# A change to a kernel

A Trainium2 kernel in raw Bass. Each change is traced through the code before it is run; then its result is given, and at the end why.

## The inputs

From the reference program:

~~~python
kernel_name = 'mk_seq_preln_d1_jaxref_r8_30298d'
_drawn_inputs = setup_inputs
def setup_inputs(seed: int=0):
    np.random.seed(seed)
    _w = jnp.asarray
    def _L0_attn_setup():
        import jax, jax.numpy as jnp
        import numpy as np
        D_MODEL = 128
        N_HEADS = 16
        D_HEAD = D_MODEL // N_HEADS
        B, L = (2, 256)
        key = jax.random.key(seed)
        ks = jax.random.split(key, 9)
        s = 1.0 / np.sqrt(D_MODEL)
        inp = {'x': jax.random.normal(ks[0], (B, L, D_MODEL), dtype=jnp.float32)}
        for i, name in enumerate(['wq', 'wk', 'wv', 'wo']):
            inp[name + '_w'] = jax.random.normal(ks[1 + 2 * i], (D_MODEL, D_MODEL), dtype=jnp.float32) * s
            inp[name + '_b'] = jax.random.normal(ks[2 + 2 * i], (D_MODEL,), dtype=jnp.float32) * 0.01
        return inp
    _L0_attn_in = _L0_attn_setup()
    def _L0_ffn_setup():
        import jax, jax.numpy as jnp
        import numpy as np
        NUM_EXPERTS = 8
        TOP_K = 2
        key = jax.random.key(seed)
        ks = jax.random.split(key, 6)
        B, S, D, H, E = (4, 128, 128, 256, NUM_EXPERTS)
        x = jax.random.normal(ks[0], (B, S, D), dtype=jnp.float32)
        Wg = jax.random.normal(ks[1], (D, E), dtype=jnp.float32) * 0.02
        W1 = jax.random.normal(ks[2], (E, D, H), dtype=jnp.float32) * 0.02
        b1 = jax.random.normal(ks[3], (E, H), dtype=jnp.float32) * 0.02
        W2 = jax.random.normal(ks[4], (E, H, D), dtype=jnp.float32) * 0.02
        b2 = jax.random.normal(ks[5], (E, D), dtype=jnp.float32) * 0.02
        return {'x': x, 'Wg': Wg, 'W1': W1, 'b1': b1, 'W2': W2, 'b2': b2}
    _L0_ffn_in = _L0_ffn_setup()
    _d = {'L0_attn_x': _L0_attn_in['x'], 'L0_attn_wq_w': _L0_attn_in['wq_w'], 'L0_attn_wq_b': _L0_attn_in['wq_b'], 'L0_attn_wk_w': _L0_attn_in['wk_w'], 'L0_attn_wk_b': _L0_attn_in['wk_b'], 'L0_attn_wv_w': _L0_attn_in['wv_w'], 'L0_attn_wv_b': _L0_attn_in['wv_b'], 'L0_attn_wo_w': _L0_attn_in['wo_w'], 'L0_attn_wo_b': _L0_attn_in['wo_b'], 'L0_ffn_Wg': _L0_ffn_in['Wg'], 'L0_ffn_W1': _L0_ffn_in['W1'], 'L0_ffn_b1': _L0_ffn_in['b1'], 'L0_ffn_W2': _L0_ffn_in['W2'], 'L0_ffn_b2': _L0_ffn_in['b2']}
    _x0 = _d['L0_attn_x']
    _d['L0_attn_x'] = jax.random.normal(jax.random.fold_in(jax.random.key(seed), 1), (8, 512, 128), dtype=_x0.dtype)
    del _x0
    return _d
def setup_inputs(seed=0):
    import zlib
    import numpy as np
    out = dict(_drawn_inputs(seed))
    spreads = {}
    factors = {'L0_attn_wq_b': 5.877,
     'L0_attn_wk_b': 8.0,
     'L0_attn_wv_b': 8.0,
     'L0_attn_wo_b': 200.0,
     'L0_ffn_Wg': 21.42,
     'L0_ffn_W1': 24.238,
     'L0_ffn_b1': 178.831,
     'L0_ffn_W2': 8.0,
     'L0_ffn_b2': 200.0}
    for name, (base, spread) in spreads.items():
        noise = np.random.default_rng([zlib.crc32(name.encode()), seed]).standard_normal(out[name].shape)
        drawn = base * np.exp(spread * noise) if base else spread * noise
        out[name] = jnp.asarray(drawn.astype(out[name].dtype))
    for name, factor in factors.items():
        out[name] = (out[name] * factor).astype(out[name].dtype)
    return out
~~~

## The kernel

This version passes the check below. Parts that the changes do not touch are left out, as marked.

~~~python
from contextlib import ExitStack
import concourse.bass as bass
from concourse import mybir
ALU = mybir.AluOpType
ACT = mybir.ActivationFunctionType
AX_X = mybir.AxisListType.X
F32 = mybir.dt.float32
BF16 = mybir.dt.bfloat16
I32 = mybir.dt.int32
U32 = mybir.dt.uint32
P = 128
HEADS = 16
DH = P // HEADS
EPS = 1e-5
def wait(eng, sem, value, most=None):
    if isinstance(value, int):
        value = value if most is None else min(value, most)
        if value <= 0:
            return
    eng.wait_ge(sem, value)
def tile_slots(stages, n_tiles):
    lags = [lag for lag, _ in stages]
    for s in range(min(lags), n_tiles + max(lags)):
        for lag, stage in stages:
            if 0 <= s - lag < n_tiles:
                stage(s - lag)
def preln_linear_attention_moe(nc, x, w_qkv, b_qkv, w_o, b_o, w_gate, w1, b1, w2, b2, out):
    B, L, D = x.shape
    E, _, H = w1.shape
    T = L // P
    N = B * T
    TOKENS = N * P
    HC = H // P
    OUTER = D * DH
    K = 2
    ROW = D + 2
    REGION = TOKENS + P
    PAD_BLOCK = E * REGION
    NOWHERE = K * TOKENS
    G = 16
    W = 4
    READ = 6
    STATE_AFTER = 7
    BLOCKS = (K * TOKENS + E * (P - 1)) // P
    RING = 4
    OUTER_RING = 3
    QKV_RING = 2 * T
    AHEAD = [range(0, T), range(T, 2 * T), range(2 * T, N)]
    assert D == P and T == 4 and H == HC * P
    with ExitStack() as ctx:
        def sb(name, shape, dt=F32):
            return ctx.enter_context(nc.sbuf_tensor(name, shape, dt))
        def sem(name):
            return ctx.enter_context(nc.semaphore(name))
        dispatched = nc.dram_tensor("dispatched", [PAD_BLOCK + P, ROW], F32, kind="Internal").ap()
        returned = nc.dram_tensor("returned", [K * TOKENS, D], F32, kind="Internal").ap()
        ident = sb("ident", [P, P])
        causal = sb("causal", [P, P])
        earlier = sb("earlier", [P, P], BF16)
# ... lines 60 to 80 left out
        eps = sb("eps", [P, 1])
        first_log = sb("first_log", [P, 1])
        log1 = sb("log1", [P, N])
        log2 = sb("log2", [P, N])
# ... lines 85 to 90 left out
        qT = sb("qT", [P, T, P])
        qkv = sb("qkv", [P, QKV_RING, 3 * D])
        outer = sb("outer", [P, OUTER_RING, OUTER])
        state = sb("state", [P, T, D])
        prod = sb("prod", [P, 2, OUTER])
        o_sb = sb("o_sb", [P, RING, D])
        oT = sb("oT", [P, RING, P])
        stats2 = sb("stats2", [P, N, 6])
        mv2 = sb("mv2", [P, N, 2])
        norm2 = sb("norm2", [P, N, 2])
        rows = sb("rows", [P, N, K, ROW])
        xn2T = sb("xn2T", [P, RING, P])
        gmax = sb("gmax", [P, T])
        shifted = sb("shifted", [P, T, E])
        expd = sb("expd", [P, T, E])
        gsum = sb("gsum", [P, T])
        grec = sb("grec", [P, T])
        top = sb("top", [P, T, E])
# ... lines 109 to 133 left out
        ps = ctx.enter_context(nc.psum_tensor("ps", [P, 8, 512], F32))
# ... lines 135 to 149 left out
        passed, fills, ident_done, masks_done, ids_done, consts = (
            sem("passed"), sem("fills"), sem("ident_done"), sem("masks_done"), sem("ids_done"), sem("consts"))
        x_in = [sem(f"x_in{b}") for b in range(B)]
        w_qkv_in, w_o_in, w_g_in, w_ffn = sem("w_qkv_in"), sem("w_o_in"), sem("w_g_in"), sem("w_ffn")
        bias_in, bias_step, bias_done = sem("bias_in"), sem("bias_step"), sem("bias_done")
        eps_done, first_done = sem("eps_done"), sem("first_done")
        stats_raw, stats_done, log1_done, rstd_done, norm_done = sem("stats_raw"), sem("stats_done"), sem("log1_done"), sem("rstd_done"), sem("norm_done")
        xn_done, T1_done, xnT_done = sem("xn_done"), sem("T1_done"), sem("xnT_done")
        qkv_mm, qkv_done, qT_mm, qT_done = sem("qkv_mm"), sem("qkv_done"), sem("qT_mm"), sem("qT_done")
        outer_done, run_done, kv_done, state_done = sem("outer_done"), sem("run_done"), sem("kv_done"), sem("state_done")
        prod_done, o_done, oT_mm, oT_done = sem("prod_done"), sem("o_done"), sem("oT_mm"), sem("oT_done")
        att_mm, x2_done = sem("att_mm"), sem("x2_done")
        stats2_raw, stats2_done, log2_done, rstd2_done, norm2_done = (
            sem("stats2_raw"), sem("stats2_done"), sem("log2_done"), sem("rstd2_done"), sem("norm2_done"))
        rows_done, T2_done, xn2T_done, lg_mm = sem("rows_done"), sem("T2_done"), sem("xn2T_done"), sem("lg_mm")
        gmax_done, shift_done, exp_done, gsum_done = sem("gmax_done"), sem("shift_done"), sem("exp_done"), sem("gsum_done")
        expert_done, grec_done, top_done, topi_done = sem("expert_done"), sem("grec_done"), sem("top_done"), sem("topi_done")
        chosen_done, pick_done, picked_done, before_done, place_mm = (
            sem("chosen_done"), sem("pick_done"), sem("picked_done"), sem("before_done"), sem("place_mm"))
        placeof_done, slot_done, dispatch_done = sem("placeof_done"), sem("slot_done"), sem("dispatch_done")
        cnt_mm, table_step, end_row_done, table_done, pads_done = sem("cnt_mm"), sem("table_step"), sem("end_row_done"), sem("table_done"), sem("pads_done")
# ... lines 171 to 176 left out
        stored = sem("stored")
        def tile(g):
            return x_sb[:, g * P:(g + 1) * P]
        def states(g):
            return (T - 1) * (g // T) + g % T if g >= 0 else 0
        def returns(t):
            return (BLOCKS - t - 1) // G + 1
        def batches(g):
            return (g + 1) // T if g >= 0 else 0
        def heads(ap):
            return ap.rearrange("p (h a) -> p h a", h=HEADS)
        def bcast(ap):
            return ap.partition_broadcast(P)
# ... lines 190 to 192 left out
        N_FILLS = 6
        N_CONSTS = 8
        block = ctx.enter_context(nc.Block())
        def apart(eng):
            eng.sem_inc(passed, 1)
        def read(engine, numbers, most):
            return nc.values_load_multi_w_load_instructions(
                numbers, engines=[engine], min_val=0, max_val=most,
                skip_runtime_bounds_check_because="the table's steps bound them")[1]
        @block.sync
        def _(sp):
            def load_x(b):
                return sp.dma_start(x_sb[:, b * T * D:(b + 1) * T * D].rearrange("p (t d) -> p t d", t=T), x_t[b])
# ... lines 206 to 228 left out
            def load_block(n):
                if n % READ == 0:
                    row_of.update(enumerate(read(mybir.EngineType.SP, row_at[0:1, n:min(n + READ, BLOCKS)], PAD_BLOCK), n))
                wait(sp, return_done[n % G], 16 * (n // G))
                sp.dma_start(xt[:, n % G, :], dispatched[bass.ds(row_of[n], P), :]).then_inc(xt_in[n % G], 16)
# ... lines 234 to 241 left out
        def _(pool):
# ... lines 243 to 249 left out
            pool.affine_select(out=hm, in_=hm, compare_op=ALU.is_ge, fill=0.0,
                               base=0, pattern=[[-DH, HEADS], [0, DH]], channel_multiplier=1).then_inc(masks_done, 1)
            pool.affine_select(out=earlier[:, :], in_=earlier[:, :], compare_op=ALU.is_ge, fill=0.0,
                               base=-1, pattern=[[1, P]], channel_multiplier=-1).then_inc(consts, 1)
            pool.wait_ge(masks_done, 2)
            pool.affine_select(out=hm, in_=hm, compare_op=ALU.is_ge, fill=0.0,
                               base=DH - 1, pattern=[[DH, HEADS], [0, DH]], channel_multiplier=-1).then_inc(masks_done, 1)
            pool.iota(expert_no[:, :], pattern=[[1, E]], base=0, channel_multiplier=0,
                      allow_small_or_imprecise_dtypes=True).then_inc(consts, 1)
            pool.iota(region_of[:, :], pattern=[[REGION, E]], base=0, channel_multiplier=0,
                      allow_small_or_imprecise_dtypes=True).then_inc(consts, 1)
            pool.iota(region_h[0:1, :], pattern=[[REGION, E]], base=0, channel_multiplier=0,
                      allow_small_or_imprecise_dtypes=True).then_inc(consts, 1)
            pool.iota(rows[:, :, :, D:ROW].bitcast(I32), pattern=[[P * K, N], [1, K], [0, ROW - D]], base=0,
                      channel_multiplier=K).then_inc(ids_done, 1)
            def outer_product(g):
                wait(pool, qkv_done, g + 1)
                wait(pool, run_done, g + 1 - OUTER_RING)
                k = heads(qkv[:, g % QKV_RING, D:2 * D]).unsqueeze(2).to_broadcast([P, HEADS, DH, DH])
                v = heads(qkv[:, g % QKV_RING, 2 * D:3 * D]).unsqueeze(3).to_broadcast([P, HEADS, DH, DH])
                pool.tensor_tensor(outer[:, g % OUTER_RING, :].rearrange("p (h b a) -> p h b a", h=HEADS, b=DH), k, v,
                                   ALU.mult).then_inc(outer_done, 1)
                if g == 0:
                    pool.iota(padding[:, D:ROW].bitcast(I32), pattern=[[0, ROW - D]], base=NOWHERE, channel_multiplier=0).then_inc(consts, 1)
                    pool.iota(block_no[:, :], pattern=[[1, BLOCKS]], base=0, channel_multiplier=0,
                              allow_small_or_imprecise_dtypes=True).then_inc(consts, 1)
                    pool.iota(block_row[:, :], pattern=[[P, BLOCKS]], base=0, channel_multiplier=0,
                              allow_small_or_imprecise_dtypes=True).then_inc(consts, 1)
                    pool.memset(one_row[:, :], 1.0).then_inc(consts, 1)
            def dispatch(g):
                wait(pool, slot_done, batches(g - g % T + T - 1))
                wait(pool, rows_done, g + 1)
                wait(pool, chosen_done, g + 1)
                apart(pool)
                for k in range(K):
                    pool.indirect_dma_start(
                        out=dispatched[:, :], out_offset=bass.IndirectOffsetOnAxis(ap=slot[:, g * K + k:g * K + k + 1], axis=0),
                        in_=rows[:, g, k, :], in_offset=None).then_inc(dispatch_done, 16)
            tile_slots([(16, dispatch), (0, outer_product)], N)
            def send_back(n):
                wait(pool, y_done, n + 1)
                apart(pool)
                pool.indirect_dma_start(
                    out=returned[:, :], out_offset=bass.IndirectOffsetOnAxis(ap=xt[:, n % G, D:D + 1].bitcast(I32), axis=0),
                    in_=y_sb[:, n % G, :], in_offset=None,
                    bounds_check=K * TOKENS - 1, oob_is_err=False).then_inc(return_done[n % G], 16)
            tile_slots([(0, send_back)], BLOCKS)
        @block.scalar
        def _(act):
# ... lines 299 to 303 left out
            act.preload_act_table_set("natural_log_exp_and_others")
            act.activation(first_log[:, :], eps[:, :], ACT.Ln).then_inc(first_done, 1)
            def deviation1(n):
                own = AHEAD[n]
                act.wait_ge(stats_done, own.stop)
                act.activation(log1[:, own.start:own.stop], mv[:, own.start:own.stop, 1], ACT.Ln, bias=eps[:, 0:1]).then_inc(log1_done, 1)
                act.wait_ge(log1_done, n + 1)
                act.activation(norm[:, own.start:own.stop, 0], log1[:, own.start:own.stop], ACT.Exp, scale=-0.5).then_inc(rstd_done, 1)
            def deviations_ahead(g):
                if g == 0 or g == 3:
                    deviation1(1 if g == 0 else 2)
            def variance_log2(g):
                wait(act, stats2_done, g + 1)
                act.activation(log2[:, g:g + 1], mv2[:, g, 1:2], ACT.Ln, bias=eps[:, 0:1]).then_inc(log2_done, 1)
            def scale2_out(g):
                wait(act, log2_done, g + 1)
                act.activation(norm2[:, g, 0:1], log2[:, g:g + 1], ACT.Exp, scale=-0.5).then_inc(rstd2_done, 1)
            def normalize(g):
                wait(act, norm_done, 1 + (g >= AHEAD[1].start) + (g >= AHEAD[2].start))
                wait(act, T1_done, g + 1 - RING)
                act.activation(xn[:, g % RING, :], tile(g), ACT.Identity, bias=norm[:, g, 1:2],
                               scale=norm[:, g, 0:1]).then_inc(xn_done, 1)
            def xnT_out(g):
                wait(act, T1_done, g + 1)
                wait(act, qkv_mm, g + 1 - RING)
                act.activation(xnT[:, g % RING, :], ps_T1, ACT.Identity).then_inc(xnT_done, 1)
            def qkv_out(g):
                old = g - QKV_RING
                wait(act, qkv_mm, g + 1)
                wait(act, outer_done, old + 1)
                wait(act, prod_done, old + 1)
                wait(act, kv_done, states(old - old % T + T - 1))
                act.activation(qkv[:, g % QKV_RING, :], ps_qkv, ACT.Identity).then_inc(qkv_done, 1)
            def exponentials(g):
                if g % T < T - 1:
                    return
                wait(act, shift_done, batches(g))
                wait(act, topi_done, g + 1 - T)
                wait(act, gsum_done, batches(g) - 1)
                act.activation(expd[:, :, :], shifted[:, :, :], ACT.Exp).then_inc(exp_done, 1)
            def rows_out(g):
                wait(act, norm2_done, g + 1)
                wait(act, x2_done, g + 1)
                act.activation(rows[:, g, :, 0:D], tile(g).unsqueeze(1).to_broadcast([P, K, D]), ACT.Identity,
                               bias=norm2[:, g, 1:2], scale=norm2[:, g, 0:1]).then_inc(rows_done, 1)
            def qT_out(g):
                if g % T == 0:
                    return
                wait(act, qT_mm, states(g))
                wait(act, oT_mm, g + 1 - T)
                act.activation(qT[:, g % T, :], ps_qT, ACT.Identity).then_inc(qT_done, 1)
            def oT_out(g):
                wait(act, oT_mm, g + 1)
                wait(act, att_mm, g + 1 - RING)
                act.activation(oT[:, g % RING, :], ps_oT, ACT.Identity).then_inc(oT_done, 1)
            def xn2T_out(g):
                wait(act, T2_done, g + 1)
                wait(act, lg_mm, g + 1 - RING)
                act.activation(xn2T[:, g % RING, :], ps_T2, ACT.Identity).then_inc(xn2T_done, 1)
            deviation1(0)
            tile_slots([(10, variance_log2), (12, exponentials), (10, scale2_out), (2, qkv_out), (11, xn2T_out), (1, xnT_out), (6, qT_out), (10, rows_out),
                        (0, normalize), (7, oT_out), (0, deviations_ahead)], N)
            act.wait_ge(table_done, 3)
            act.wait_ge(w_ffn, (3 + HC) * 16)
            bias_at = {}
            def bias_registers(n):
                if n % READ == 0:
                    bias_at.update(enumerate(read(mybir.EngineType.Activation, b1_at[0:1, n:min(n + READ, BLOCKS)], (E - 1) * HC), n))
            def xT_out(n):
                wait(act, TX_done, n + 1)
                wait(act, h_mm, n + 1 - W)
                act.activation(xT[:, n % W, :], ps_x[n % 2], ACT.Identity).then_inc(xT_done, 1)
            def hT_out(n):
                wait(act, h_mm, n + 1)
                wait(act, y_mm, n + 1 - W)
                for c in range(HC):
                    act.activation(hT[:, n % W, c, :], ps_h[n % 2][:, c * P:(c + 1) * P], ACT.Relu,
                                   bias=b1_col[:, bass.ds(bias_at[n] + c, 1)]).then_inc(hT_done, 1)
            tile_slots([(1, xT_out), (3, hT_out), (-3, bias_registers)], BLOCKS)
            for b in range(B):
# ... lines 384 to 386 left out
        def _(dve):
            dve.memset(bias_bc[:, :], 0.0).then_inc(bias_step, 1)
            dve.memset(eps[:, :], EPS).then_inc(eps_done, 1)
            dve.memset(ident[:, :], 0.0).then_inc(fills, 1)
            dve.memset(causal[:, :], 1.0).then_inc(fills, 1)
# ... lines 392 to 398 left out
            def mean1_out(b):
                own = range(b * T, (b + 1) * T)
                dve.wait_ge(x_in[b], 16)
                for g in own:
                    dve.bn_stats(stats[:, g, :], tile(g)).then_inc(stats_raw, 1)
                for g in own:
                    dve.wait_ge(stats_raw, g + 1)
                    dve.bn_aggr(mv[:, g, :], stats[:, g, :]).then_inc(stats_done, 1)
            def scale1_out(n):
                own = AHEAD[n]
                dve.wait_ge(rstd_done, n + 1)
                dve.scalar_tensor_tensor(out=norm[:, own.start:own.stop, 1], in0=mv[:, own.start:own.stop, 0], scalar=-1.0,
                                         in1=norm[:, own.start:own.stop, 0], op0=ALU.mult, op1=ALU.mult).then_inc(norm_done, 1)
            def scales_ahead(g):
                if g == 2:
                    scale1_out(2)
            def add_residual(g):
                wait(dve, att_mm, g + 1)
                dve.tensor_tensor(tile(g), ps_att, tile(g), ALU.add).then_inc(x2_done, 1)
            def stats2_out(g):
                wait(dve, x2_done, g + 1)
                apart(dve)
                dve.bn_stats(stats2[:, g, :], tile(g)).then_inc(stats2_raw, 1)
            def mean2_out(g):
                wait(dve, stats2_raw, g + 1)
                dve.bn_aggr(mv2[:, g, :], stats2[:, g, :]).then_inc(stats2_done, 1)
            def shift2_out(g):
                wait(dve, rstd2_done, g + 1)
                dve.tensor_scalar(norm2[:, g, 1:2], mv2[:, g, 0:1], -1.0, norm2[:, g, 0:1], ALU.mult, ALU.mult).then_inc(norm2_done, 1)
            def attend(g):
                wait(dve, run_done, g + 1)
                wait(dve, qkv_done, g + 1)
                wait(dve, o_done, g - 1)
                q = heads(qkv[:, g % QKV_RING, 0:D]).unsqueeze(2).to_broadcast([P, HEADS, DH, DH])
                run = ps_run[g % 2].rearrange("p u f -> p (u f)").rearrange("p (h b a) -> p h b a", h=HEADS, b=DH)
                dve.tensor_tensor(prod[:, g % 2, :].rearrange("p (h b a) -> p h b a", h=HEADS, b=DH), run, q,
                                  ALU.mult).then_inc(prod_done, 1)
            def state_out(g):
                if g % T == 0:
                    return
                wait(dve, kv_done, states(g))
                wait(dve, oT_mm, g + 1 - T)
                dve.tensor_tensor(state[:, g % T, :], ps_state, headmask[:, :], ALU.mult).then_inc(state_done, 1)
            def attend_sum(g):
                wait(dve, prod_done, g + 1)
                wait(dve, oT_mm, g + 1 - RING)
                dve.tensor_reduce(o_sb[:, g % RING, :], prod[:, g % 2, :].rearrange("p (f a) -> p f a", a=DH),
                                  AX_X, ALU.add).then_inc(o_done, 1)
            def over_e(ap):
                return ap[:, :].unsqueeze(2).to_broadcast([P, T, E])
            def softmax_start(g):
                if g % T < T - 1:
                    return
                wait(dve, lg_mm, g + 1)
                dve.tensor_reduce(gmax[:, :], ps_lg, AX_X, ALU.max).then_inc(gmax_done, 1)
                wait(dve, gmax_done, batches(g))
                dve.tensor_tensor(shifted[:, :, :], ps_lg, over_e(gmax), ALU.subtract).then_inc(shift_done, 1)
            def softmax_end(g):
                if g % T < T - 1:
                    return
                b = g // T
                wait(dve, exp_done, b + 1)
                for u in range(T):
                    dve.max(top[:, u, :], expd[:, u, :]).then_inc(top_done, 1)
                dve.tensor_reduce(gsum[:, :], expd[:, :, :], AX_X, ALU.add).then_inc(gsum_done, 1)
                for u in range(T):
                    wait(dve, top_done, T * b + u + 1)
                    apart(dve)
                    dve.max_index(top_i[:, u, :], top[:, u, :], expd[:, u, :]).then_inc(topi_done, 1)
                wait(dve, topi_done, g + 1)
                wait(dve, expert_done, 1)
                if g + STATE_AFTER < N:
                    wait(dve, kv_done, states(g + STATE_AFTER))
                dve.tensor_tensor(pick[:, :, :, :], top_i[:, :, 0:K].unsqueeze(3).to_broadcast([P, T, K, E]),
                                  ps_expert.unsqueeze(1).unsqueeze(1).to_broadcast([P, T, K, E]),
                                  ALU.is_equal).then_inc(pick_done, 1)
                wait(dve, gsum_done, b + 1)
                dve.reciprocal(grec[:, :], gsum[:, :]).then_inc(grec_done, 1)
                wait(dve, grec_done, b + 1)
                wait(dve, ids_done, 1)
                for u in range(T):
                    dve.tensor_scalar(rows[:, g + 1 - T + u, :, D + 1], top[:, u, 0:K], grec[:, u:u + 1], None,
                                      ALU.mult).then_inc(chosen_done, 1)
                wait(dve, pick_done, b + 1)
                with nc.allow_low_precision("zero or one is exact in bfloat16"):
                    dve.tensor_reduce(picked[:, b, 0:T, :], pick[:, :, :, :].rearrange("p t k e -> p t e k"),
                                      AX_X, ALU.add).then_inc(picked_done, 1)
                wait(dve, picked_done, b + 1)
                wait(dve, before_done, b + 1)
                with nc.allow_low_precision("whole numbers up to 64 are exact in bfloat16"):
                    dve.tensor_reduce(picked[:, b + 1, T, :], picked[:, b, :, :].rearrange("p t e -> p e t"),
                                      AX_X, ALU.add).then_inc(before_done, 1)
            def places(g):
                if g % T < T - 1:
                    return
                b = g // T
                wait(dve, place_mm, b + 1)
                dve.tensor_tensor(place_of[:, :, :, :], pick[:, :, :, :], ps_place.unsqueeze(2).to_broadcast([P, T, K, E]),
                                  ALU.mult).then_inc(placeof_done, 1)
                wait(dve, placeof_done, b + 1)
                with nc.allow_low_precision("a single term of each sum is not zero"):
                    dve.tensor_reduce(slot[:, b * T * K:(b + 1) * T * K].rearrange("p (t k) -> p t k", t=T), place_of[:, :, :, :],
                                      AX_X, ALU.add).then_inc(slot_done, 1)
# ... lines 502 to 514 left out
            scale1_out(1)
            for b in range(2, B):
                mean1_out(b)
            dve.wait_ge(masks_done, 3)
            dve.wait_ge(consts, 4)
            dve.tensor_copy(ps_expert, expert_no[:, :]).then_inc(expert_done, 1)
            tile_slots([(6, stats2_out), (6, mean2_out), (5, add_residual), (9, softmax_end), (1, attend_sum),
                        (8, softmax_start), (0, attend), (0, scales_ahead), (9, places), (6, shift2_out),
                        (2, state_out)], N)
            dve.wait_ge(consts, N_CONSTS)
            steps = 0
            def step(ins):
                nonlocal steps
                steps += 1
                ins.then_inc(table_step, 1)
                dve.wait_ge(table_step, steps)
# ... lines 531 to 536 left out
            dve.tensor_tensor(past[:, :, :], block_no[:, :].unsqueeze(2).to_broadcast([1, BLOCKS, E]),
                              end_block[:, :].unsqueeze(1).to_broadcast([1, BLOCKS, E]), ALU.is_ge).then_inc(table_step, 1)
            dve.tensor_scalar(jump[:, :], n_blocks[:, :], -float(P), float(REGION), ALU.mult, ALU.add).then_inc(table_step, 1)
            steps += 1
            dve.wait_ge(table_step, steps)
# ... lines 542 to 544 left out
            dve.tensor_tensor(skipped[:, :, :], past[:, :, :], jump[:, :].unsqueeze(1).to_broadcast([1, BLOCKS, E]),
                              ALU.mult).then_inc(table_step, 1)
            steps += 1
            dve.wait_ge(table_step, steps)
            dve.tensor_scalar(w1_at[:, :], expert_f[:, :], float(E - 1), float(H), ALU.min, ALU.mult).then_inc(table_done, 1)
            dve.tensor_scalar(b1_at[:, :], expert_f[:, :], float(E - 1), float(HC), ALU.min, ALU.mult).then_inc(table_done, 1)
            dve.tensor_scalar(w2_at[:, :], expert_f[:, :], float(E - 1), float(D), ALU.min, ALU.mult).then_inc(table_done, 1)
            steps += 1
            dve.wait_ge(table_step, steps)
            step(dve.tensor_reduce(row_f[:, :], skipped[:, :, :], AX_X, ALU.add))
            step(dve.tensor_tensor(row_f[:, :], row_f[:, :], block_row[:, :], ALU.add))
            dve.tensor_scalar(row_at[:, :], row_f[:, :], float(PAD_BLOCK), None, ALU.min).then_inc(table_done, 1)
            dve.wait_ge(table_done, 3)
            dve.wait_ge(w_ffn, (3 + HC) * 16)
            w1_from, b2_from = {}, {}
            def registers(n):
                if n % READ == 0:
                    last = min(n + READ, BLOCKS)
                    w1_from.update(enumerate(read(mybir.EngineType.DVE, w1_at[0:1, n:last], (E - 1) * H), n))
                    b2_from.update(enumerate(read(mybir.EngineType.DVE, w2_at[0:1, n:last], (E - 1) * D), n))
            def w1_out(n):
                wait(dve, h_mm, n + 1 - W)
                dve.tensor_copy(w1_of[:, n % W, :], w1_sb[:, bass.ds(w1_from[n], H)]).then_inc(w1_done, 1)
            def y_out(n):
                wait(dve, y_mm, n + 1)
                wait(dve, y_done, n - 1)
                dve.tensor_tensor(yb[:, n % 2, :], ps_y[n % 2], b2_bc[:, bass.ds(b2_from[n], D)], ALU.add).then_inc(yb_done, 1)
            def y_weighted(n):
                wait(dve, yb_done, n + 1)
                wait(dve, return_done[n % G], 16 * (n // G))
                dve.tensor_scalar(y_sb[:, n % G, :], yb[:, n % 2, :], xt[:, n % G, D + 1:D + 2], None, ALU.mult).then_inc(y_done, 1)
            tile_slots([(5, y_out), (6, y_weighted), (0, w1_out), (-3, registers)], BLOCKS)
            for b in range(B):
# ... lines 578 to 582 left out
                dve.tensor_tensor(x2_b, x2_b, y_b[:, :, 1, :], ALU.add).then_inc(both_added, 1)
        @block.tensor
        def _(pe):
            def transpose1(g):
                wait(pe, xn_done, g + 1)
                wait(pe, xnT_done, g)
                wait(pe, oT_done, g - 6)
                pe.transpose(ps_T1, xn[:, g % RING, :], ident[:, :]).then_inc(T1_done, 1)
            def project(g):
                wait(pe, xnT_done, g + 1)
                wait(pe, qkv_done, g)
                wait(pe, shift_done, batches(g - 10))
                pe.matmul(ps_qkv, xnT[:, g % RING, :], wqkv_sb[:, :], start=True, stop=False)
                wait(pe, bias_done, 4)
                pe.matmul(ps_qkv, ones[:, :], bias_parts[:, 0:3 * D], start=False, stop=True).then_inc(qkv_mm, 1)
            def q_transposed(g):
                if g % T == 0:
                    return
                wait(pe, qkv_done, g + 1)
                wait(pe, xnT_done, g + 5, N)
                wait(pe, qT_done, states(g) - 1)
                wait(pe, xn2T_done, g - 5)
                pe.transpose(ps_qT, qkv[:, g % QKV_RING, 0:D], ident[:, :]).then_inc(qT_mm, 1)
            def sum_state(g):
                if g % T == 0:
                    return
                u = g - 1
                if g == 1:
                    pe.wait_ge(expert_done, 1)
                wait(pe, qkv_done, g)
                wait(pe, state_done, states(g) - 1)
                pe.matmul(ps_state, qkv[:, u % QKV_RING, D:2 * D], qkv[:, u % QKV_RING, 2 * D:3 * D],
                          start=(u % T == 0), stop=True, skip_group_check=True).then_inc(kv_done, 1)
            def running_sums(g):
                wait(pe, outer_done, g + 1)
                wait(pe, prod_done, g - 1)
                if g == 0:
                    pe.wait_ge(masks_done, 1)
                for u in range(2):
                    mm = pe.matmul(ps_run[g % 2][:, u, :], causal[:, :], outer[:, g % OUTER_RING, 512 * u:512 * (u + 1)],
                                   start=True, stop=True)
                mm.then_inc(run_done, 1)
            def o_transposed(g):
                wait(pe, o_done, g + 1)
                wait(pe, oT_done, g)
                wait(pe, qT_done, states(min(g + 1, N - 1)))
                wait(pe, xn2T_done, g - 3)
                mm = pe.matmul(ps_oT, o_sb[:, g % RING, :], ident[:, :], start=True, stop=(g % T == 0))
                if g % T:
                    wait(pe, state_done, states(g))
                    mm = pe.matmul(ps_oT, state[:, g % T, :], qT[:, g % T, :], start=False, stop=True)
                mm.then_inc(oT_mm, 1)
            def project_out(g):
                wait(pe, oT_done, g + 1)
                wait(pe, x2_done, g)
                if g == 0:
                    pe.wait_ge(w_o_in, 16)
                pe.matmul(ps_att, oT[:, g % RING, :], wo_sb[:, :], start=True, stop=False)
                pe.matmul(ps_att, ones[:, :], bias_parts[:, 3 * D:4 * D], start=False, stop=True).then_inc(att_mm, 1)
            def transpose2(g):
                wait(pe, rows_done, g + 1)
                wait(pe, oT_done, g + 4, N)
                wait(pe, xn2T_done, g)
                pe.transpose(ps_T2, rows[:, g, 0, 0:D], ident[:, :]).then_inc(T2_done, 1)
            def gate(g):
                wait(pe, xn2T_done, g + 1)
                wait(pe, qkv_done, g + 10, N)
                wait(pe, shift_done, batches(g - 1))
                if g == 0:
                    pe.wait_ge(w_g_in, 16)
                pe.matmul(ps_lg[:, g % T, :], xn2T[:, g % RING, :], wg_sb[:, :], start=True, stop=True).then_inc(lg_mm, 1)
            def rank(g):
                if g % T < T - 1:
                    return
# ... lines 657 to 660 left out
                wait(pe, before_done, b + 1)
                wait(pe, x2_done, g + 5, N)
                wait(pe, placeof_done, b)
                pe.matmul(ps_place, earlier[:, :], picked[:, b, 0:T, :], start=True, stop=False, skip_group_check=True)
# ... lines 665 to 668 left out
                pe.matmul(ps_place, ones[:, :], picked[:, b, T, :].unsqueeze(1).to_broadcast([P, T, E]),
                          start=False, stop=False, skip_group_check=True)
                pe.matmul(ps_place, ones[:, :], region_h[:, :].unsqueeze(1).to_broadcast([P, T, E]),
                          start=False, stop=True, skip_group_check=True).then_inc(place_mm, 1)
            pe.wait_ge(ident_done, 1)
            pe.wait_ge(w_qkv_in, 16)
            tile_slots([(3, running_sums), (11, gate), (5, q_transposed), (7, o_transposed), (5, sum_state), (1, project),
                        (0, transpose1), (10, transpose2), (7, project_out), (12, rank)], N)
            pe.wait_ge(before_done, B + 1)
            pe.wait_ge(placeof_done, B)
            pe.matmul(ps_cnt, ones[:, 0:1], picked[:, B, T, :], start=True, stop=True).then_inc(cnt_mm, 1)
            pe.wait_ge(table_done, 3)
            pe.wait_ge(w_ffn, (3 + HC) * 16)
            w2_from = {}
            def registers(n):
                if n % READ == 0:
                    w2_from.update(enumerate(read(mybir.EngineType.PE, w2_at[0:1, n:min(n + READ, BLOCKS)], (E - 1) * D), n))
            def transpose_x(n):
                pe.wait_ge(xt_in[n % G], 16 * (n // G + 1))
                wait(pe, xT_done, n - 1)
                pe.transpose(ps_x[n % 2], xt[:, n % G, 0:D], ident[:, :]).then_inc(TX_done, 1)
            def hidden(n):
                wait(pe, xT_done, n + 1)
                wait(pe, w1_done, n + 1)
                wait(pe, hT_done, HC * (n - 1))
                for c in range(HC):
                    mm = pe.matmul(ps_h[n % 2][:, c * P:(c + 1) * P], w1_of[:, n % W, c * P:(c + 1) * P], xT[:, n % W, :],
                                   start=True, stop=True)
                mm.then_inc(h_mm, 1)
            def output(n):
                wait(pe, hT_done, HC * (n + 1))
                wait(pe, yb_done, n - 1)
                for c in range(HC):
                    mm = pe.matmul(ps_y[n % 2], hT[:, n % W, c, :], w2_sb[:, c, bass.ds(w2_from[n], D)],
                                   start=(c == 0), stop=(c == HC - 1))
                mm.then_inc(y_mm, 1)
            tile_slots([(2, hidden), (0, transpose_x), (4, output), (-3, registers)], BLOCKS)
_OUT = (8, 512, 128)
def kernel(L0_attn_x, L0_attn_wq_w, L0_attn_wq_b, L0_attn_wk_w, L0_attn_wk_b, L0_attn_wv_w, L0_attn_wv_b,
# ... lines 708 to 725 left out
    args = {name: nc.dram_tensor(name, a.shape, mybir.dt.from_np(a.dtype), kind="ExternalInput").ap()
            for name, a in arrays.items()}
    out = nc.dram_tensor("out", _OUT, F32, kind="ExternalOutput").ap()
# ... lines 729 to 732 left out
~~~

## The check

Each version is built for the chip and then run in the instruction-level simulator with its race detector on. The run must end, and the outputs must be finite and agree with the reference within bounds. A version can fail by a data race, a semaphore race, a deadlock, NaN or inf, wrong values, a read of memory that it has not written, or a refusal by the build. The simulator fills memory that was never written with NaN and refuses most reads of bytes that still belong to an earlier tile. The race detector takes semaphore waits and drains, with what follows from them, as order. Queue order serves between TensorE's matmuls and transposes, except in the row-tile case below; on another engine it does not order a compute instruction's write after an earlier compute instruction's read, whatever the distance. It also counts as data races, when nothing orders them, two engines on one PSUM bank and 32-partition quadrant, reads included; two matmuls from different row tiles of one tiling mode into one bank and quadrant; and two Pool instructions in which different Q7 cores both read or both write the same 16 partitions, the cores being counted from each operand's start partition. A wait on an engine's compute instruction covers its earlier compute instructions. Most reads of SBUF or PSUM bytes last written under another tensor's name are refused, padding included.

## Change 1, to the kernel above

~~~diff
--- before.py
+++ after.py
@@ -43,8 +43,8 @@
     STATE_AFTER = 7
     BLOCKS = (K * TOKENS + E * (P - 1)) // P
     RING = 4
-    OUTER_RING = 3
-    QKV_RING = 2 * T
+    OUTER_RING = 4
+    QKV_RING = 3 * T
     AHEAD = [range(0, T), range(T, 2 * T), range(2 * T, N)]
     assert D == P and T == 4 and H == HC * P
     with ExitStack() as ctx:
@@ -95,8 +95,9 @@
         prod = sb("prod", [P, 2, OUTER])
         o_sb = sb("o_sb", [P, RING, D])
         oT = sb("oT", [P, RING, P])
-        stats2 = sb("stats2", [P, N, 6])
-        mv2 = sb("mv2", [P, N, 2])
+        mean2 = sb("mean2", [P, N])
+        spread2 = sb("spread2", [P, N])
+        unread = sb("unread", [P, 2, D])
         norm2 = sb("norm2", [P, N, 2])
         rows = sb("rows", [P, N, K, ROW])
         xn2T = sb("xn2T", [P, RING, P])
@@ -156,11 +157,11 @@
         stats_raw, stats_done, log1_done, rstd_done, norm_done = sem("stats_raw"), sem("stats_done"), sem("log1_done"), sem("rstd_done"), sem("norm_done")
         xn_done, T1_done, xnT_done = sem("xn_done"), sem("T1_done"), sem("xnT_done")
         qkv_mm, qkv_done, qT_mm, qT_done = sem("qkv_mm"), sem("qkv_done"), sem("qT_mm"), sem("qT_done")
-        outer_done, run_done, kv_done, state_done = sem("outer_done"), sem("run_done"), sem("kv_done"), sem("state_done")
+        outer_pool, outer_dve, run_done, kv_done, state_done = sem("outer_pool"), sem("outer_dve"), sem("run_done"), sem("kv_done"), sem("state_done")
         prod_done, o_done, oT_mm, oT_done = sem("prod_done"), sem("o_done"), sem("oT_mm"), sem("oT_done")
         att_mm, x2_done = sem("att_mm"), sem("x2_done")
-        stats2_raw, stats2_done, log2_done, rstd2_done, norm2_done = (
-            sem("stats2_raw"), sem("stats2_done"), sem("log2_done"), sem("rstd2_done"), sem("norm2_done"))
+        mean2_done, spread2_done, log2_done, rstd2_done, norm2_done = (
+            sem("mean2_done"), sem("spread2_done"), sem("log2_done"), sem("rstd2_done"), sem("norm2_done"))
         rows_done, T2_done, xn2T_done, lg_mm = sem("rows_done"), sem("T2_done"), sem("xn2T_done"), sem("lg_mm")
         gmax_done, shift_done, exp_done, gsum_done = sem("gmax_done"), sem("shift_done"), sem("exp_done"), sem("gsum_done")
         expert_done, grec_done, top_done, topi_done = sem("expert_done"), sem("grec_done"), sem("top_done"), sem("topi_done")
@@ -263,12 +264,14 @@
             pool.iota(rows[:, :, :, D:ROW].bitcast(I32), pattern=[[P * K, N], [1, K], [0, ROW - D]], base=0,
                       channel_multiplier=K).then_inc(ids_done, 1)
             def outer_product(g):
+                if g % 2:
+                    return
                 wait(pool, qkv_done, g + 1)
                 wait(pool, run_done, g + 1 - OUTER_RING)
                 k = heads(qkv[:, g % QKV_RING, D:2 * D]).unsqueeze(2).to_broadcast([P, HEADS, DH, DH])
                 v = heads(qkv[:, g % QKV_RING, 2 * D:3 * D]).unsqueeze(3).to_broadcast([P, HEADS, DH, DH])
                 pool.tensor_tensor(outer[:, g % OUTER_RING, :].rearrange("p (h b a) -> p h b a", h=HEADS, b=DH), k, v,
-                                   ALU.mult).then_inc(outer_done, 1)
+                                   ALU.mult).then_inc(outer_pool, 1)
                 if g == 0:
                     pool.iota(padding[:, D:ROW].bitcast(I32), pattern=[[0, ROW - D]], base=NOWHERE, channel_multiplier=0).then_inc(consts, 1)
                     pool.iota(block_no[:, :], pattern=[[1, BLOCKS]], base=0, channel_multiplier=0,
@@ -312,12 +315,32 @@
             def deviations_ahead(g):
                 if g == 0 or g == 3:
                     deviation1(1 if g == 0 else 2)
+            def mean2_out(g):
+                wait(act, x2_done, g + 1)
+                act.activation(unread[:, 0, :], tile(g), ACT.Identity, scale=-1.0 / D,
+                               accum_out=mean2[:, g:g + 1]).then_inc(mean2_done, 1)
+            def spread2_out(g):
+                wait(act, mean2_done, g + 1)
+                act.activation(unread[:, 1, :], tile(g), ACT.Square, bias=mean2[:, g:g + 1],
+                               accum_out=spread2[:, g:g + 1]).then_inc(spread2_done, 1)
             def variance_log2(g):
-                wait(act, stats2_done, g + 1)
-                act.activation(log2[:, g:g + 1], mv2[:, g, 1:2], ACT.Ln, bias=eps[:, 0:1]).then_inc(log2_done, 1)
+                wait(act, spread2_done, g + 1)
+                act.activation(log2[:, g:g + 1], spread2[:, g:g + 1], ACT.Ln, bias=eps[:, 0:1], scale=1.0 / D).then_inc(log2_done, 1)
             def scale2_out(g):
                 wait(act, log2_done, g + 1)
                 act.activation(norm2[:, g, 0:1], log2[:, g:g + 1], ACT.Exp, scale=-0.5).then_inc(rstd2_done, 1)
+            def shift2_out(g):
+                wait(act, rstd2_done, g + 1)
+                act.activation(norm2[:, g, 1:2], mean2[:, g:g + 1], ACT.Identity, scale=norm2[:, g, 0:1]).then_inc(norm2_done, 1)
+            def chosen(g):
+                if g % T < T - 1:
+                    return
+                b = g // T
+                wait(act, ids_done, 1)
+                wait(act, grec_done, b + 1)
+                for u in range(T):
+                    act.activation(rows[:, g + 1 - T + u, :, D + 1], top[:, u, 0:K], ACT.Identity,
+                                   scale=grec[:, u:u + 1]).then_inc(chosen_done, 1)
             def normalize(g):
                 wait(act, norm_done, 1 + (g >= AHEAD[1].start) + (g >= AHEAD[2].start))
                 wait(act, T1_done, g + 1 - RING)
@@ -330,7 +353,8 @@
             def qkv_out(g):
                 old = g - QKV_RING
                 wait(act, qkv_mm, g + 1)
-                wait(act, outer_done, old + 1)
+                wait(act, outer_pool, old // 2 + 1)
+                wait(act, outer_dve, (old + 1) // 2)
                 wait(act, prod_done, old + 1)
                 wait(act, kv_done, states(old - old % T + T - 1))
                 act.activation(qkv[:, g % QKV_RING, :], ps_qkv, ACT.Identity).then_inc(qkv_done, 1)
@@ -361,8 +385,9 @@
                 wait(act, lg_mm, g + 1 - RING)
                 act.activation(xn2T[:, g % RING, :], ps_T2, ACT.Identity).then_inc(xn2T_done, 1)
             deviation1(0)
-            tile_slots([(10, variance_log2), (12, exponentials), (10, scale2_out), (2, qkv_out), (11, xn2T_out), (1, xnT_out), (6, qT_out), (10, rows_out),
-                        (0, normalize), (7, oT_out), (0, deviations_ahead)], N)
+            tile_slots([(10, mean2_out), (12, exponentials), (10, spread2_out), (0, qkv_out), (10, variance_log2), (11, xn2T_out), (10, scale2_out),
+                        (-1, xnT_out), (10, shift2_out), (6, qT_out), (10, rows_out), (-2, normalize), (7, oT_out), (13, chosen),
+                        (-2, deviations_ahead)], N)
             act.wait_ge(table_done, 3)
             act.wait_ge(w_ffn, (3 + HC) * 16)
             bias_at = {}
@@ -410,21 +435,20 @@
                 dve.scalar_tensor_tensor(out=norm[:, own.start:own.stop, 1], in0=mv[:, own.start:own.stop, 0], scalar=-1.0,
                                          in1=norm[:, own.start:own.stop, 0], op0=ALU.mult, op1=ALU.mult).then_inc(norm_done, 1)
             def scales_ahead(g):
-                if g == 2:
+                if g == 0:
                     scale1_out(2)
             def add_residual(g):
                 wait(dve, att_mm, g + 1)
                 dve.tensor_tensor(tile(g), ps_att, tile(g), ALU.add).then_inc(x2_done, 1)
-            def stats2_out(g):
-                wait(dve, x2_done, g + 1)
-                apart(dve)
-                dve.bn_stats(stats2[:, g, :], tile(g)).then_inc(stats2_raw, 1)
-            def mean2_out(g):
-                wait(dve, stats2_raw, g + 1)
-                dve.bn_aggr(mv2[:, g, :], stats2[:, g, :]).then_inc(stats2_done, 1)
-            def shift2_out(g):
-                wait(dve, rstd2_done, g + 1)
-                dve.tensor_scalar(norm2[:, g, 1:2], mv2[:, g, 0:1], -1.0, norm2[:, g, 0:1], ALU.mult, ALU.mult).then_inc(norm2_done, 1)
+            def outer_product(g):
+                if g % 2 == 0:
+                    return
+                wait(dve, qkv_done, g + 1)
+                wait(dve, run_done, g + 1 - OUTER_RING)
+                k = heads(qkv[:, g % QKV_RING, D:2 * D]).unsqueeze(2).to_broadcast([P, HEADS, DH, DH])
+                v = heads(qkv[:, g % QKV_RING, 2 * D:3 * D]).unsqueeze(3).to_broadcast([P, HEADS, DH, DH])
+                dve.tensor_tensor(outer[:, g % OUTER_RING, :].rearrange("p (h b a) -> p h b a", h=HEADS, b=DH), k, v,
+                                  ALU.mult).then_inc(outer_dve, 1)
             def attend(g):
                 wait(dve, run_done, g + 1)
                 wait(dve, qkv_done, g + 1)
@@ -458,6 +482,7 @@
                     return
                 b = g // T
                 wait(dve, exp_done, b + 1)
+                wait(dve, chosen_done, T * b)
                 for u in range(T):
                     dve.max(top[:, u, :], expd[:, u, :]).then_inc(top_done, 1)
                 dve.tensor_reduce(gsum[:, :], expd[:, :, :], AX_X, ALU.add).then_inc(gsum_done, 1)
@@ -474,11 +499,6 @@
                                   ALU.is_equal).then_inc(pick_done, 1)
                 wait(dve, gsum_done, b + 1)
                 dve.reciprocal(grec[:, :], gsum[:, :]).then_inc(grec_done, 1)
-                wait(dve, grec_done, b + 1)
-                wait(dve, ids_done, 1)
-                for u in range(T):
-                    dve.tensor_scalar(rows[:, g + 1 - T + u, :, D + 1], top[:, u, 0:K], grec[:, u:u + 1], None,
-                                      ALU.mult).then_inc(chosen_done, 1)
                 wait(dve, pick_done, b + 1)
                 with nc.allow_low_precision("zero or one is exact in bfloat16"):
                     dve.tensor_reduce(picked[:, b, 0:T, :], pick[:, :, :, :].rearrange("p t k e -> p t e k"),
@@ -518,9 +538,8 @@
             dve.wait_ge(masks_done, 3)
             dve.wait_ge(consts, 4)
             dve.tensor_copy(ps_expert, expert_no[:, :]).then_inc(expert_done, 1)
-            tile_slots([(6, stats2_out), (6, mean2_out), (5, add_residual), (9, softmax_end), (1, attend_sum),
-                        (8, softmax_start), (0, attend), (0, scales_ahead), (9, places), (6, shift2_out),
-                        (2, state_out)], N)
+            tile_slots([(5, add_residual), (9, softmax_end), (1, attend_sum), (8, softmax_start), (0, attend), (0, scales_ahead),
+                        (9, places), (2, state_out), (-2, outer_product)], N)
             dve.wait_ge(consts, N_CONSTS)
             steps = 0
             def step(ins):
@@ -586,12 +605,12 @@
             def transpose1(g):
                 wait(pe, xn_done, g + 1)
                 wait(pe, xnT_done, g)
-                wait(pe, oT_done, g - 6)
+                wait(pe, oT_done, g - 8)
                 pe.transpose(ps_T1, xn[:, g % RING, :], ident[:, :]).then_inc(T1_done, 1)
             def project(g):
                 wait(pe, xnT_done, g + 1)
                 wait(pe, qkv_done, g)
-                wait(pe, shift_done, batches(g - 10))
+                wait(pe, shift_done, batches(g - 12))
                 pe.matmul(ps_qkv, xnT[:, g % RING, :], wqkv_sb[:, :], start=True, stop=False)
                 wait(pe, bias_done, 4)
                 pe.matmul(ps_qkv, ones[:, :], bias_parts[:, 0:3 * D], start=False, stop=True).then_inc(qkv_mm, 1)
@@ -599,7 +618,7 @@
                 if g % T == 0:
                     return
                 wait(pe, qkv_done, g + 1)
-                wait(pe, xnT_done, g + 5, N)
+                wait(pe, xnT_done, g + 7, N)
                 wait(pe, qT_done, states(g) - 1)
                 wait(pe, xn2T_done, g - 5)
                 pe.transpose(ps_qT, qkv[:, g % QKV_RING, 0:D], ident[:, :]).then_inc(qT_mm, 1)
@@ -614,7 +633,7 @@
                 pe.matmul(ps_state, qkv[:, u % QKV_RING, D:2 * D], qkv[:, u % QKV_RING, 2 * D:3 * D],
                           start=(u % T == 0), stop=True, skip_group_check=True).then_inc(kv_done, 1)
             def running_sums(g):
-                wait(pe, outer_done, g + 1)
+                wait(pe, outer_dve if g % 2 else outer_pool, g // 2 + 1)
                 wait(pe, prod_done, g - 1)
                 if g == 0:
                     pe.wait_ge(masks_done, 1)
@@ -646,7 +665,7 @@
                 pe.transpose(ps_T2, rows[:, g, 0, 0:D], ident[:, :]).then_inc(T2_done, 1)
             def gate(g):
                 wait(pe, xn2T_done, g + 1)
-                wait(pe, qkv_done, g + 10, N)
+                wait(pe, qkv_done, g + 12, N)
                 wait(pe, shift_done, batches(g - 1))
                 if g == 0:
                     pe.wait_ge(w_g_in, 16)
@@ -672,8 +691,8 @@
                           start=False, stop=True, skip_group_check=True).then_inc(place_mm, 1)
             pe.wait_ge(ident_done, 1)
             pe.wait_ge(w_qkv_in, 16)
-            tile_slots([(3, running_sums), (11, gate), (5, q_transposed), (7, o_transposed), (5, sum_state), (1, project),
-                        (0, transpose1), (10, transpose2), (7, project_out), (12, rank)], N)
+            tile_slots([(3, running_sums), (11, gate), (5, q_transposed), (7, o_transposed), (5, sum_state), (-1, project),
+                        (-2, transpose1), (10, transpose2), (12, rank), (7, project_out)], N)
             pe.wait_ge(before_done, B + 1)
             pe.wait_ge(placeof_done, B)
             pe.matmul(ps_cnt, ones[:, 0:1], picked[:, B, T, :], start=True, stop=True).then_inc(cnt_mm, 1)
~~~

### Trace

1. The hunks in order.
 - Rings: OUTER_RING 3→4, QKV_RING 8→12.
 - SBUF: stats2 and mv2 go; mean2, spread2 [P,32] and unread [P,2,128] come.
 - Semaphores: outer_done splits into outer_pool and outer_dve; mean2_done and spread2_done replace the stats2 pair.
 - Pool: outer_product keeps even g only.
 - ACT: gains mean2_out, spread2_out, shift2_out, chosen; qkv_out waits change; lags of qkv_out, xnT_out, normalize and deviations_ahead drop by two.
 - DVE: loses the statistics, shift2_out and the rows weights; gains odd outer_product and a wait on chosen_done; scale1_out(2) moves to g == 0.
 - PE: project and transpose1 move two slots earlier; the bank waits shift by two; rank precedes project_out.

2. Space. outer grows 1024·4 = 4096 B, qkv 4·384·4 = 6144 B, unread 1024 B, mean2 and spread2 256 B; stats2 and mv2 return 1024 B. Net growth is 10496 B per partition. Declarations are partly left out. Visible large ones: x_sb 32·128·4 = 16384; qkv 12·1536 = 18432; outer 16384; prod 8192; rows 32·2·130·4 = 33280; w1_sb 8·256·4 = 8192; w2_sb 2·8·128·4 = 8192; xt 16·130·4 = 8320; y_sb 8192; w1_of, hT, xT 4096+4096+2048; state, qT, o_sb, oT, xn, xnT, xn2T 2048 each. The sum is about 150 KiB, plus the table rows: BLOCKS = (8192+1016)//128 = 71, so past and skipped are 2272 B each. The Trainium skill (SBUF page) gives about 208 KiB usable; the known part leaves room.

3. qkv slot reuse. At g = 12, old = 0: outer_pool ≥ 1 (product 0), outer_dve ≥ 0, prod_done ≥ 1, kv_done ≥ states(3) = 3. At g = 13, old = 1: outer_pool ≥ 1, outer_dve ≥ 1 (product 1). At old = 2: pool ≥ 2, dve ≥ 1. At old = 19 (g = 31): pool ≥ 10, dve ≥ 10. For old = -1: pool -1//2+1 = 0, and dve 0. PE's q_transposed also reads qkv; is it covered? For old = 1, q_transposed(1) issues in slot 6 after sum_state? List order at PE slot s: q_transposed(s-5), then sum_state(s-5). kv_done ≥ 3 means sum_state(3), slot 8, after q_transposed(3); a wait on an instruction covers earlier ones. Covered.

4. outer reuse. Slot g%4; Pool product 4 waits run_done ≥ 1, DVE product 5 waits run_done ≥ 2; running_sums(g) reads slot g%4 and waits dve for odd g at g//2+1: g=1 →1, g=3→2; even g=2→ pool 2. Pool and DVE write different slots. Exact.

5. ACT statistics. mean2 = -mean (accumulating -x/128). spread2 = sum (x-mean)². Ln(spread/128 + eps), then Exp(-0.5·) = rstd. shift2 = mean2·rstd = -mean·rstd. The values agree with the old bn_aggr pair. The accumulator: does it start at zero for each instruction? ScalarE's accumulator output adds fp32 results along the free dim, as far as the Trainium skill's table page states the accumulator; that the destination is overwritten is likely. mean2 is not initialised anywhere; a kept old content would be NaN, but the operand is an output.
 Writes to unread[:,0,:] by successive ACT mean2_out(g) and mean2_out(g+1): write after write on the same engine. Is it ordered by waits? Between them ACT's spread2_out(g) waits mean2_done ≥ g+1, which covers mean2_out(g) before mean2_out(g+1). For unread[:,1,:], variance_log2 waits spread2_done ≥ g+1, in the same slot, before the next. Closed. Square: is it in natural_log_exp_and_others? The Trainium skill names filler functions in every set, and the back end loads otherwise; correctness is not at stake.

6. norm2 order: scale2_out writes [g,0], shift2_out waits rstd2_done, writes [g,1], rows_out waits norm2_done g+1, which covers the earlier rstd2. tile(g): rows_out, mean2_out and spread2_out read after x2_done; normalize(g) reads tile(g) before add_residual(g) writes it on DVE: the chain att_mm(g) ← oT ← ... ← xn_done(g) orders it. The later write of tile is the final addition, after everything returns; rows_out lies before dispatch.

7. chosen: rows[:, ., :, D+1] written by ACT after ids_done (Pool iota wrote both D and D+1 columns) and grec_done ≥ b+1. top: written by dve.max before grec; top_done precedes grec on DVE's queue, with waits (max_index waits top_done); the grec wait covers earlier DVE instructions. rows_out writes columns 0:D, disjoint. PE transpose2 reads 0:D. Next top write: DVE waits chosen_done ≥ T·b, all previous chosen done. grec rewritten at b+1 after that same wait. gsum: reciprocal(b) reads, next tensor_reduce to gsum in batch b+1: is it ordered on DVE? Previously wait grec_done ≥ b+1 gave this on DVE itself. Now chosen_done ≥ T·(b+1) before the next batch's max, and chosen waited grec_done; transitively ordered.
 Pool dispatch(g) waits chosen_done ≥ g+1, rows_done ≥ g+1: with the chosen count g+1, u-order is tile order, so exact.

8. Waits removed with the DVE blocks. The old wait grec_done also preceded tensor_reduce(picked); that waits pick_done itself. stats2_out had apart(dve); it was a passed increment only. exponentials writes expd (ACT): waits topi_done ≥ g+1-T and gsum_done; unchanged. ids_done on DVE is gone; other DVE use of rows: none printed.

9. PSUM banks; lines giving the layout are left out. Pairings are inferred from waits: transpose1(g) issued at slot g-2 waited oT_done g-6 at slot g; the other occupant is o_transposed(g-7), g-9 now: at slot s = g-2, last issued earlier was o_transposed(s-1-7) = g-10 and in slot s o_transposed precedes transpose1 in the list? The order is running_sums, gate, q_transposed, o_transposed(s-7 = g-9), sum_state, project, transpose1(g). So oT_done ≥ g-8 covers g-9. Correct. Or ps_T1 with ps_qT: q_transposed waits xnT_done g+5 formerly: at slot g+5, transposes up to g+4 issued, needing g+5 counts. Now at slot g+5, transpose1 issued up to g+4+2 = g+6, count g+7. Correct.
 project(g), slot g-1+... lag -1: s = g-1; gate(s-11 = g-12) precedes it; its last batch through g-12 needs shift_done batches(g-12). gate(g) at slot g+11: project issued through slot g+10, tile g+11, count g+12. Correct.
 transpose2's oT_done g+4: at slot g+10, o_transposed(g+3) issued before; unchanged. rank moved before project_out: at slot g+12, project_out issued through slot g+11 = tile g+4, count g+5; rank waits x2_done g+5. That now matches exactly. With the old order project_out(g+5) came after rank? The old list put project_out before rank, having issued g+5 in that slot, so x2_done g+5 left the last open.
 That old case concerned ps_att and ps_place; project_out(g) in turn waits x2_done g, and for rank's bank the DVE reader is places(b), which waits place_mm.

10. Does project_out(g+5), now after rank(g), collide with places(g) on DVE? Both readers are DVE if the bank is shared: PE writes ps_att while DVE reads ps_place in places(g), DVE slot g+9. DVE's slot-s order: add_residual(s-5), …, places(s-9). project_out(g+5) waits only oT_done and x2_done ≥ g+5, i.e. add_residual(g+4), which is in DVE slot g+9 before places(g) in that slot. So project_out(g+5) would not wait for placeof. Is the bank shared? rank's wait x2_done g+5 guards exactly against ps_att's reader, so sharing looks likely; yet before the change project_out(g+5) came first and rank waited only x2_done ≥ g+5, leaving matmul g+5 unread: add_residual(g+5) is DVE slot g+10, which would race rank's writes. DVE add_residual(g+5) comes after places(g) in DVE order, and places(g) waits place_mm, so the rank writes precede add_residual(g+5). So the old order was safe. In the new order: rank(g) writes ps_place, places(g) reads it on DVE, while project_out(g+5) on PE, next in queue, writes ps_att without waiting for placeof_done. What gates project_out(g+5)? oT_done ≥ g+6: oT_out(g+5), ACT slot g+12, after o_transposed(g+5), which waits o_done(g+5): attend_sum(g+5), DVE slot g+6, long earlier. In ACT slot g+12, exponentials(g) precedes it, gated by shift_done at DVE slot g+8. Nothing there waits placeof_done. So under sharing, the PE write and places(g)'s read are unordered.

11. Can sharing be settled? PSUM has 8 banks. ps_run needs 4 (two pairs of [2,512]). Four remain for T1, qT, oT, T2, qkv, lg, att, place, state, expert. Waits pair: T1/qT/oT/T2 perhaps two banks, qkv/lg one, state/expert by the expert_done and kv_done waits. ps_att and ps_place: rank's x2_done wait has no data purpose, since rank's operands are earlier, ones, picked and region_h. Thus it protects ps_att's reader on a shared bank. T1 and oT/qT/T2 take one bank, qkv with lg another, state with expert another, att with place the fourth: the count closes at 8.

12. Middle trip, g = 3, slot 15: PE rank(3) increments place_mm to 1, then project_out(8) with oT_done ≥ 9 and x2_done ≥ 8. DVE slot 12: add_residual(7) gives x2_done 8, softmax_end(3), ..., places(3) waits place_mm 1. project_out(8) starts as places(3) reads. Could oT_done 9 be delayed past places? oT_out(8), ACT slot 15, follows rows_out(5) with x2_done 6 and mean2_out(5), and qkv_out(15): old 3, needing prod_done 4, outer_dve 2, kv_done 3. xnT_out(16) needs T1_done. normalize(17) is early. chosen(2) returns; chosen(3) is in slot 16. None needs DVE past places(3). PE's own earlier work in slot 15 needs xn2T_done 5 and qkv_done 16. No closing edge appears. DVE's tensor_tensor in places and the matmul touch one bank on all quadrants.

13. Remaining: scales_ahead at g = 0 on DVE waits rstd_done 3; deviation1(2) is deviations_ahead(3) at ACT slot 1. At ACT slot 1 before it: qkv_out(1), xnT_out(2), normalize(3), needing PE project(1), T1. DVE slot 0: attend(0) first needs run_done 1, attainable. DVE scale1_out(2) waits stats of all batches, done beforehand. attend_sum(0) later; ACT slot 1 needs nothing from it. No cycle. normalize(8) at ACT slot 6 waits norm_done 3, available. DVE outer_product(1) runs at slot -1 and needs qkv_done 2, at ACT slot 1, before deviations_ahead; PE project(1) slot 0. Progress holds.

14. Weighing: values, rings and semaphore counts hold. The swap of rank and project_out removes the order that made places(g) precede any later write to the bank inferred as shared by ps_att and ps_place. project_out(g+5) then writes while DVE reads place ranks. The forecast is a PSUM bank race; the uncertainty is the unseen bank layout and the unseen waits of rank, which stand before the matmuls and cannot cover a later DVE read.

Verdict before the run: it fails with a data race (chance of passing: 27 in 100).

### Result

The version failed with a data race.

~~~text
PsumBankConflict: PSUM bank conflict (core 0): DVE READ(ps) and the earlier PE WRITE(ps) both use PSUM bank 7, partitions 0-31, and nothing orders them: the earlier instruction is PE instruction #144 and engine DVE is only synchronized with PE instructions through #142.
Prior Instruction I-6647 :  PE Matmult out=[dt.float32@ps_set+3584:[[4096, 128], [1, 128]]] in=[dt.bfloat16@bias_parts_set+384:[[512, 128], [1, 128]], dt.bfloat16@ones_set:[[128, 128], [1, 128]]] start_tensor_calc=False stop_tensor_calc=True tile_size=(128, 128) tile_position=(0, 0)  update:S[att_mm]++1
Current Instruction I-4236 : DVE TensorTensor wait:S[place_mm]>=1 out=[dt.float32@place_of_set:[[64, 128], [1, 64]]] in=[dt.float32@pick_set:[[64, 128], [1, 64]], dt.float32@ps_set+3712:[[4096, 128], [8, 4], [0, 2], [1, 8]]] op=AluOpType.mult  update:S[placeof_done]++1
~~~

## Trying a fix

Steps 10 to 12 found this fault. PE #144, at `ps_set+3584`, is the second matmul of `project_out(8)`; `ps_set+3712` is `ps_place` in `places(3)`, both in bank 7. `place_mm` covers PE only through #142. Putting `project_out` back before `rank` places #144 under that wait.

~~~diff
--- before.py
+++ after.py
@@ -693,5 +693,5 @@
             pe.wait_ge(w_qkv_in, 16)
             tile_slots([(3, running_sums), (11, gate), (5, q_transposed), (7, o_transposed), (5, sum_state), (-1, project),
-                        (-2, transpose1), (10, transpose2), (12, rank), (7, project_out)], N)
+                        (-2, transpose1), (10, transpose2), (7, project_out), (12, rank)], N)
             pe.wait_ge(before_done, B + 1)
             pe.wait_ge(placeof_done, B)
~~~

`places(g)` now waits for `rank(g)`, queued behind `project_out(g+5)`. `project_out(g+6)` waits for `add_residual(g+5)`, which follows `places(g)` on DVE. `rank` still waits for `x2_done` g+5, and those additions precede `places(g)`, so no wait cycle appears. Space and counts do not move. The risk is a second fault behind the first, in the shifted bank waits or the ACT statistics; a recount of the printed ones finds none. Chance of passing: 87 in 100.

The patched version passed the check.

The run confirms the order of `project_out` before `rank` in the simulator; the patched version was not run on a chip. It cures the fault: `place_mm` covers the attention write, and the next write waits for an addition behind `places`. It gives up one line of the change, the early place of `rank`. One way to keep `rank` first would be a `placeof_done` wait in `project_out`, which no run tested.

## Why change 1 failed

The deciding rule comes from the check: two engines on one PSUM bank and quadrant need an order, whichever columns they touch. Before the change, list order and the wait on `place_mm` gave it. The Trainium skill's PSUM page says a TensorE write overlapping a VectorE read there raises `PSUM_COLLISION` and mostly gives the reader wrong data. A run on a chip would be at risk of both whenever the two overlap in time.

The trace in hindsight. Step 10 decided it, and step 12 gave the actual pair; both hold. Step 9's remark that the old order left the last `x2_done` open is taken back in step 10. The bank sharing in steps 9 to 11 was inferred from waits, the layout lines being left out; the message settles it for `ps_att` and `ps_place`. The other bank pairings in step 11 remain a guess. Step 2's space total and step 5's accumulator start rested partly on unprinted facts. The patched version keeps both, along with the new rings, split semaphores, ACT statistics and shifted lags, so the check bears them out together, none of them alone.

To carry over. When stages in a slot list are reordered, check for each pair sharing a PSUM bank and quadrant whether the consumer's waits still put its read after the other stage's earlier write. A write that they no longer cover must itself be ordered after that read.
